# A change to a kernel

A Trainium2 kernel in raw Bass. Each change is traced through the code before it is run; then its result is given, and at the end why.

## The inputs

From the reference program:

~~~python
kernel_name = 'mk_xattn_ffn_d2_seqx_r4_91e8bc'
~~~

The reference program's inputs, by name, type and shape:

~~~text
x: float32 [4, 512, 512]
ctx_1024: float32 [4, 512, 256]
L0_xattn_in_proj_w: float32 [512, 256]
L0_xattn_conv_w: float32 [512, 1, 4]
L0_xattn_conv_b: float32 [512]
L0_xattn_x_proj_w: float32 [48, 512]
L0_xattn_dt_proj_w: float32 [512, 16]
L0_xattn_dt_proj_b: float32 [512]
L0_xattn_A_log: float32 [512, 16]
L0_xattn_D: float32 [512]
L0_ffn_Wr: float32 [512, 32]
L0_ffn_Wg: float32 [32, 512, 352]
L0_ffn_Wu: float32 [32, 512, 352]
L0_ffn_Wd: float32 [32, 352, 512]
L0_ffn_Wsg: float32 [512, 1408]
L0_ffn_Wsu: float32 [512, 1408]
L0_ffn_Wsd: float32 [1408, 512]
L0_ffn_Wse: float32 [512, 1]
L1_xattn_Wq: float32 [512, 512]
L1_xattn_bq: float32 [512]
L1_xattn_Wk: float32 [256, 512]
L1_xattn_bk: float32 [512]
L1_xattn_Wv: float32 [256, 512]
L1_xattn_bv: float32 [512]
L1_xattn_Wkv_dca: float32 [256, 1024]
L1_xattn_bkv_dca: float32 [1024]
L1_xattn_qn_w: float32 [32]
L1_xattn_qn_b: float32 [32]
L1_xattn_kn_w: float32 [32]
L1_xattn_kn_b: float32 [32]
L1_xattn_kn_dca_w: float32 [32]
L1_xattn_kn_dca_b: float32 [32]
L1_xattn_Wo: float32 [512, 512]
L1_xattn_bo: float32 [512]
L1_ffn_router_w: float32 [512, 32]
L1_ffn_router_bias: float32 [32]
L1_ffn_w_gate: float32 [32, 512, 256]
L1_ffn_w_up: float32 [32, 512, 256]
L1_ffn_w_down: float32 [32, 256, 512]
L1_ffn_sw_gate: float32 [512, 512]
L1_ffn_sw_up: float32 [512, 512]
L1_ffn_sw_down: float32 [512, 512]
~~~

## The kernel

This version passes the check below. Parts that the changes do not touch are left out, as marked.

~~~python
from contextlib import ExitStack
import numpy as np
import concourse.bass as bass
from concourse import mybir
F32 = mybir.dt.float32
BF16 = mybir.dt.bfloat16
I32 = mybir.dt.int32
ALU = mybir.AluOpType
ACT = mybir.ActivationFunctionType
AX_X = mybir.AxisListType.X
P = 128
B, S, H = 4, 512, 512
T = B * S
NT = T // P
# ... lines 15 to 21 left out
E = 32
# ... lines 23 to 27 left out
HALF = P // 2
NHALF1 = (T * K1 + E * (HALF - 1)) // HALF
NTILE1 = (NHALF1 + 1) // 2
NSLOT1 = NTILE1 * P
# ... lines 32 to 40 left out
NG = NH // HG
GW = HG * HD
ND = HG * DCA
# ... lines 44 to 50 left out
def hold(eng, sem, value, held):
    eng.wait_ge(sem, value)
    eng.sem_inc(held, 1)
class Pools:
    def __init__(self, nc, ctx):
        self.nc, self.ctx, self.sems, self.from0 = nc, ctx, [], []
    def sb(self, name, shape, dt=F32):
        return self.ctx.enter_context(self.nc.sbuf_tensor(name, shape, dt))
    def ps(self, name, shape):
        return self.ctx.enter_context(self.nc.psum_tensor(name, shape, F32))
# ... lines 61 to 66 left out
    def start_at_one(self):
        for i, s in enumerate(s for s in self.sems if s not in self.from0):
            (self.nc.gpsimd, self.nc.vector, self.nc.scalar, self.nc.sync)[i % 4].sem_inc(s, 1)
# ... lines 70 to 73 left out
def constants(nc, pl, c):
# ... lines 75 to 83 left out
    c["held"] = pl.sem("held")
    with ExitStack() as ctx, nc.Block() as block:
        own = lambda name, shape, dt=F32: ctx.enter_context(nc.sbuf_tensor(name, shape, dt))
        tri_all = own("tri_all", [P, P])
        idx_i = own("idx_i", [P, E], I32)
        tile_i = own("tile_i", [P, 3], I32)
        @block.gpsimd
        def _(pool):
# ... lines 92 to 96 left out
            pool.iota(idx_i[:, :], [[CAP, E]], base=1, channel_multiplier=0).then_inc(filled, 1)
            pool.iota(tile_i[:, :], [[1, 3]], base=0, channel_multiplier=3).then_inc(filled, 1)
            pool.wait_ge(filled, 7)
            pool.affine_select(out=c["ident"][:, :], in_=c["ident"][:, :], compare_op=ALU.not_equal, fill=1.0,
                               base=0, pattern=[[-1, P]], channel_multiplier=1).then_inc(made, 1)
            pool.affine_select(out=tri_all[:, :], in_=tri_all[:, :], compare_op=ALU.is_gt, fill=0.0,
                               base=0, pattern=[[1, P]], channel_multiplier=-1).then_inc(made, 1)
# ... lines 104 to 112 left out
def mamba_stage(nc, pl0, c, I, D, x):
    with ExitStack() as ctx:
        pl = Pools(nc, ctx)
        ctx.callback(pl.clear)
        RING = 4
        HB = TB // 2
# ... lines 119 to 153 left out
        sem = {n: pl.sem0("m_" + n) for n in (
            "win", "weights", "xin", "ctxin", "pad", "aexp", "aneg", "diag", "inproj", "xpadc", "conv", "u", "xproj",
            "xdc", "bcout", "bcin0", "bcin1", "bcin2", "bcin3", "dtmm", "abs", "relu", "exp", "onep", "corr", "ln",
            "soft", "dtsum", "dt", "du", "dA", "dBu", "scan", "hc", "dterm", "sum", "stats", "ve", "rs", "nb", "gate", "yz",
            "tr", "xadd", "zfill", "tap", "tapped")}
# ... lines 159 to 161 left out
        half = lambda h: slice(h * HB, (h + 1) * HB)
        FILLS = (T + P) // P + 1 + n_zero
        def convolved(b, t):
            return t + 1 if b == 0 else TB * b - HB + t + 1
        with nc.Block() as block:
# ... lines 167 to 206 left out
            def _(pool):
                def fill(i):
                    wide = bc(c["zeros"][:, :], 1, H // P)
                    if i <= (T + P) // P:
                        r = T + i * P
                        pool.dma_start(D["x0"][r:r + P, :].rearrange("p (c z) -> p c z", z=P), wide).then_inc(sem["zfill"], 16)
                    else:
                        r = (i - (T + P) // P - 1) * P
# ... lines 215 to 218 left out
                for it in range(N_IT):
# ... lines 220 to 223 left out
                    for h in range(2):
# ... lines 225 to 229 left out
                        pool.tensor_tensor(hc[:, it % 2, half(h), :], hs[:, it % 2, half(h), :],
# ... lines 231 to 233 left out
            def _(act):
# ... lines 235 to 292 left out
                def added(b, ts):
# ... lines 294 to 311 left out
                for it in range(N_IT):
                    b, n = it // NST, it % NST
                    if b > 0:
                        if n == 3:
                            added(b - 1, (0, 1))
                        if n == 4:
                            added(b - 1, (2, 3))
# ... lines 319 to 351 left out
            def _(dve):
# ... lines 353 to 416 left out
                def added(b, ts):
# ... lines 418 to 421 left out
                def core(it, halves=range(2)):
                    b, n, q = it // NST, it % NST, it % RING
                    dve.wait_ge(bcin[q], 32 * (it // RING + 1))
                    for h in halves:
                        if it > 0 or h > 0:
                            dve.wait_ge(sem["scan"], 2 * it + h)
                        dve.tensor_tensor(ps_b[:, :, :], du[:, b % 2, half(h), :], bc(bcst[:, q, 0, :], 1, HB), ALU.mult)\
# ... lines 429 to 433 left out
                        dve.tensor_tensor_scan(hs[:, it % 2, half(h), :].rearrange(flat),
                                               dA[:, it % 2, half(h), :].rearrange(flat),
# ... lines 436 to 461 left out
                added(B - 1, range(TB))
            @block.tensor
            def _(pe):
# ... lines 465 to 508 left out
                def turned(b, ls):
                    for lt in ls:
# ... lines 511 to 513 left out
                        elif b < B - 1:
# ... lines 515 to 583 left out
def select(dve, pause, step, ts, vals, m8, k, W, seg, gt, eq, cnt, cum):
# ... lines 585 to 593 left out
    step(dve.tensor_tensor(eq, vals, kth, ALU.is_equal))
    step(dve.tensor_reduce(cnt, gt, AX_X, ALU.add), wait=False)
# ... lines 596 to 600 left out
def route_stage(nc, c, I, D, x, L, route, ahead=None, out=None):
# ... lines 602 to 604 left out
    R = f"r{L}_"
# ... lines 606 to 609 left out
    with ExitStack() as ctx:
        pl = Pools(nc, ctx)
        ctx.callback(pl.clear)
        sb = lambda n, shape, dt=F32: pl.sb(R + n, shape, dt)
# ... lines 614 to 634 left out
        else:
# ... lines 636 to 639 left out
            base = sb("base", [P, E])
# ... lines 641 to 651 left out
        token_i = sb("token_i", [P, NT], I32)
# ... lines 653 to 655 left out
        if L == 1:
# ... lines 657 to 666 left out
            ti = sb("ti", [P, E], I32)
# ... lines 668 to 670 left out
            tei = sb("tei", [P, 3], I32)
# ... lines 672 to 678 left out
        sem = {n: pl.sem(R + n) for n in (
            "win", "winfirst", "wdin", "wrin", "stats", "ve", "rs", "xn", "tr", "xnT", "logits", "lgT", "back", "lg", "centred", "score", "gate",
            "chain", "sel", "pos", "idx", "idx0", "g", "u", "sg", "h", "down", "xadd", "eid", "eidout", "iota", "ones", "seg", "xout", "ahead")}
# ... lines 682 to 689 left out
        with nc.Block() as block:
            @block.sync
            def _(sp):
# ... lines 693 to 698 left out
                if L == 0:
# ... lines 700 to 703 left out
                    for b in range(B):
# ... lines 705 to 726 left out
                        if b == 2:
                            sp.wait_ge(sem["u"], 1 + B * FC)
                            load(A["row0"], D["xs0"][0:P, :])
# ... lines 730 to 736 left out
                else:
                    for a in range(2):
                        sp.dma_start(out[T + a * P:T + (a + 1) * P, :].rearrange("p (a z) -> p a z", z=P),
# ... lines 740 to 752 left out
            def _(pool):
# ... lines 754 to 762 left out
                pool.iota(token_i[:, :], [[P, NT]], base=1, channel_multiplier=1).then_inc(sem["iota"], 1)
# ... lines 764 to 766 left out
                for t in range(NT):
# ... lines 768 to 771 left out
                    for k in range(K):
# ... lines 773 to 777 left out
                        pool.indirect_dma_start(slots[:, :], bass.IndirectOffsetOnAxis(scat[:, t, k:k + 1], 0),
                                                xn[:, t, 0:XU], None, bounds_check=nslot - 1, oob_is_err=False)\
# ... lines 780 to 829 left out
            def _(dve):
# ... lines 831 to 837 left out
                def pause():
                    dve.sem_inc(c["held"], 1)
# ... lines 840 to 870 left out
                def slots_of(b, base1, between=None):
# ... lines 872 to 887 left out
                    for j in range(TB):
                        step(dve.tensor_tensor(hit[:, j, :, :], bc(slot[:, j, :], 1, K), bc(k8[:, j, 0:K], 2, E),
                                               ALU.is_equal), wait=j == TB - 1)
# ... lines 891 to 900 left out
                def first_slots(base1):
                    for t in range(TB):
# ... lines 903 to 907 left out
                        step(dve.tensor_tensor(one, bc(slot, 1, K), bc(kt[:, 0:K], 2, E), ALU.is_equal), wait=False)
# ... lines 909 to 936 left out
                dve.wait_ge(sem["iota"], 1 + 1)
# ... lines 938 to 945 left out
                else:
                    four = sb_[:, :, :].rearrange("p t (g i) -> p (t g) i", i=GR // 2)
                    for half in (range(0, NT // 2), range(NT // 2, NT)):
                        dve.wait_ge(sem["lg"], 1 + (half[-1] + 1) // TB)
                        at = slice(half[0], half[-1] + 1)
                        gat = slice(half[0] * GR, (half[-1] + 1) * GR)
# ... lines 952 to 963 left out
                        select(dve, pause, step, half, gs, m8, GSEL, GR, seg8, gm, geq, cnt, gcum)
                        step(dve.tensor_tensor(four[:, gat, :], four[:, gat, :],
                                               bc(gm[:, at, :].rearrange("p t g -> p (t g)"), 2, GR // 2), ALU.mult))
                        select(dve, pause, step, half, sb_, m8, K, E, seg, sel, eq, cnt, cum)
# ... lines 968 to 988 left out
                else:
                    step(dve.memset(ones_e[:, :], 1.0), wait=False)
                    step(dve.tensor_scalar(tf[:, :], ps_r[:, 0:E], 1.0, float(HALF - 1), ALU.max, ALU.add))
# ... lines 992 to 996 left out
                    step(dve.tensor_tensor(base[:, :], tcum[:, :], tf[:, :], ALU.subtract))
                    step(dve.tensor_scalar(base[:, :], base[:, :], float(HALF), 1.0, ALU.mult, ALU.add))
                    base1 = base
# ... lines 1000 to 1046 left out
            def _(pe):
                if L == 0:
                    pe.wait_ge(sem["wrin"], 1 + 16)
                def turn(b):
# ... lines 1051 to 1103 left out
                for b in range(B):
                    turn(b)
# ... lines 1106 to 1126 left out
def attention_tiles(pl, xnT, x):
# ... lines 1128 to 1136 left out
    a["row0"] = flat(3)[:, 0:XW]
# ... lines 1138 to 1163 left out
def expert_stage0(nc, c, I, D, x, A, first, xs):
    FR = F0 - 2 * P
    TILES = E // 2
    RING = 3
    XR = ROWS0
    HR = 3
    f3 = "p a b -> p (a b)"
    assert 2 * CAP == P
# ... lines 1172 to 1176 left out
    with ExitStack() as ctx:
        pl = Pools(nc, ctx)
        ctx.callback(pl.clear)
        W = first + [tile_views(pl.sb("e0_w2", [P, NT * XW]))]
        row = lambda t: A["row0"] if t == 0 else xs[:, t % XR, :]
# ... lines 1182 to 1186 left out
        yo = pl.sb("e0_yo", [P, RING, H])
        slot_i = pl.sb("e0_sloti", [P, TILES], I32)
        slot1 = pl.sb("e0_slot1", [P, TILES])
        spare_i = pl.sb("e0_sparei", [P, 1], I32)
        spare1 = pl.sb("e0_spare1", [P, 1])
# ... lines 1192 to 1196 left out
        dest = pl.sb("e0_dest", [P, RING, 1], I32)
# ... lines 1198 to 1212 left out
        sem = {n: pl.sem0("e0_" + n) for n in (
            "in0", "in1", "in2", "row0", "row1", "row2", "row3", "hin", "maskin", "tr", "xsT", "g", "u", "sg", "h", "htr", "hT",
            "down", "yo", "out", "preset", "iota", "named", "chosen", "rowed", "dest", "const", "ctxd", "meaned", "centred",
# ... lines 1216 to 1229 left out
        with nc.Block() as block:
            @block.sync
            def _(sp):
                def rows(t):
                    sp.dma_start(xs[:, t % XR, :], D["xs0"][t * P:(t + 1) * P, :]).then_inc(row_in[t % XR], 16)
                def fetch(t):
                    q = t % RING
                    if t >= RING:
                        sp.wait_ge(sem["down"], t - RING + 1)
                        sp.wait_ge(sem["dest"], t - RING + 1)
# ... lines 1240 to 1250 left out
            def _(pool):
                pool.iota(slot_i[:, :], [[P, TILES]], base=1, channel_multiplier=1).then_inc(sem["iota"], 1)
                pool.iota(spare_i[:, :], [[1, 1]], base=T + 1, channel_multiplier=1).then_inc(sem["iota"], 1)
                pool.memset(which[:, :], float(T + P)).then_inc(sem["const"], 1)
# ... lines 1255 to 1259 left out
                pool.affine_select(out=which[:, :], in_=which[:, :], compare_op=ALU.is_ge, fill=0.0, base=-CAP,
                                   pattern=[[0, 1]], channel_multiplier=1).then_inc(sem["iota"], 1)
                for m, top, width, span in ((mask_r, ND, HD, DCA), (mask_c, P, DCA, HD), (mask_b, P, HD, HD)):
                    pool.affine_select(out=m[0:top, :, :], in_=m[0:top, :, :], compare_op=ALU.is_ge, fill=0.0, base=0,
                                       pattern=[[-span, HG], [0, width]], channel_multiplier=1).then_inc(sem["const"], 1)
                for i, (m, top, width, span) in enumerate(((mask_r, ND, HD, DCA), (mask_c, P, DCA, HD), (mask_b, P, HD, HD))):
                    pool.wait_ge(sem["const"], 6 + i)
                    pool.affine_select(out=m[0:top, :, :], in_=m[0:top, :, :], compare_op=ALU.is_ge, fill=0.0, base=span - 1,
                                       pattern=[[span, HG], [0, width]], channel_multiplier=-1).then_inc(sem["const"], 1)
                def add(t):
                    pool.wait_ge(sem["yo"], t + 1)
                    if t > 0:
                        pool.wait_ge(sem["out"], 16 * t)
                    pool.indirect_dma_start(D["x0"][:, :], bass.IndirectOffsetOnAxis(dest[:, t % RING, 0:1], 0), yo[:, t % RING, :],
                                            None, bounds_check=2 * (T + P) - 1, oob_is_err=True, compute_op=ALU.add)\
# ... lines 1275 to 1296 left out
            def _(act):
# ... lines 1298 to 1302 left out
                def empty(t):
# ... lines 1304 to 1307 left out
                    act.wait_ge(sem["dest"], t + 1)
                    act.activation(yo[:, t % RING, :], ps_o[:, t % 2, :], ACT.Copy, scale=wrow[:, t % RING, :]).then_inc(sem["yo"], 1)
# ... lines 1310 to 1341 left out
            def _(dve):
# ... lines 1343 to 1355 left out
                def addressed(t):
# ... lines 1357 to 1360 left out
                    if t >= RING:
                        dve.wait_ge(sem["yo"], t - RING + 1)
                        dve.wait_ge(sem["out"], 16 * (t - RING + 1))
                    dve.scalar_tensor_tensor(out=mine[:, t % 2, :], in0=r[:, H + K0:H + 2 * K0], scalar=slot1[:, t:t + 1],
                                             in1=r[:, H:H + K0], op0=ALU.is_equal, op1=ALU.mult).then_inc(sem["named"], 1)
                    dve.scalar_tensor_tensor(out=pad[:, t % 2, :], in0=r[:, H + 2 * K0:H + 2 * K0 + 1], scalar=0.0,
                                             in1=spare1[:, :], op0=ALU.is_equal, op1=ALU.mult).then_inc(sem["named"], 1)
# ... lines 1368 to 1372 left out
                    dve.tensor_tensor(dest[:, q, :], row_f[:, t % 2, :], which[:, :], ALU.add).then_inc(sem["dest"], 1)
# ... lines 1374 to 1389 left out
                def head_in(name):
                    n = head_no[name]
                    landed(dve, name)
                    if n >= HR:
                        before = heads[n - HR]
                        landed(dve, (turn_of[before[0]], before[1]))
# ... lines 1396 to 1399 left out
                    dve.sem_inc(sem["cent"], 1)
# ... lines 1401 to 1431 left out
                dve.wait_ge(sem["iota"], 3)
                dve.tensor_copy(slot1[:, :], slot_i[:, :]).then_inc(sem["preset"], 1)
                dve.tensor_copy(spare1[:, :], spare_i[:, :]).then_inc(sem["preset"], 1)
# ... lines 1435 to 1469 left out
            def _(pe):
                half = lambda z: slice(z * CAP, (z + 1) * CAP)
# ... lines 1472 to 1480 left out
                def up(t):
# ... lines 1482 to 1485 left out
                    for ps, w, name in ((ps_g, "wg", "g"), (ps_u, "wu", "u")):
                        if t > 0:
                            pe.wait_ge(sem["sg"] if name == "g" else sem["h"], t)
                        for k in range(KH):
                            for z in range(2):
                                i = pe.matmul(ps[half(z), 0:F0], xsT[:, t % 2, k, half(z)], W[t % RING][w][:, z, k, :],
# ... lines 1492 to 1501 left out
                def down(t):
                    pe.wait_ge(sem["hT"], t + 1)
                    if t >= 2:
                        pe.wait_ge(sem["yo"], t - 1)
                    for f, m in chunks:
                        for z in range(2):
                            i = pe.matmul(ps_o[half(z), t % 2, :], hT[0:m, t % 2, f, half(z)], W[t % RING]["wd"][0:m, z, f, :],
# ... lines 1509 to 1511 left out
                def vacant(name):
                    assert number[name] == emitted[0], name
                    emitted[0] += 1
                    if number[name] >= 2:
                        pe.wait_ge(free[number[name] % 2], number[name] // 2)
                    return bank(name)
                def done(ins, name):
                    ins.then_inc(full[number[name] % 2], 1)
                def project(name, src, w, top=P):
                    at = vacant(name)
                    for k in range(KC):
                        i = pe.matmul(ps_a[0:top, at, :], src[k], w[:, k, :], start=k == 0, stop=k == KC - 1)
                    done(i, name)
                def key(j):
                    pe.wait_ge(sem["centred"], 2)
                    project(("K", j), [ctxT[:, k, j * P:(j + 1) * P] for k in range(KC)], wk)
                def turn_head(kind, j):
                    name = ("KDT" if kind == "KD" else "KT", j)
                    at = vacant(name)
                    n = head_no[kind, j]
                    pe.wait_ge(sem["hn"], n + 1)
                    top = B * DCA if kind == "KD" else P
                    for g in range(NG):
                        i = pe.transpose(ps_a[:, at, g * top:(g + 1) * top],
                                         hd[0:top, n % HR, g * HG:(g + 1) * HG, :].rearrange(f3), ident[0:top, 0:top])
                    done(i, name)
                def dca_key():
                    pe.wait_ge(sem["centred"], 4)
                    project(("KD", 0), [ctxd1[:, k, :, :].rearrange(f3) for k in range(KC)], wkd, B * DCA)
                def dca_value(a):
                    pe.wait_ge(sem["ctxd"], KC * HG)
                    project(("VD", a), [ctxd[:, k, 2 * a:2 * a + 2, :, :].rearrange("p b h s -> p (b h s)") for k in range(KC)], wvd)
                turn_rows(0)
                for t in range(TILES):
                    up(t)
                    if t + 1 < TILES:
                        turn_rows(t + 1)
                    if 1 <= t < 5:
                        key(t - 1)
                    if t == 5:
                        dca_key()
                    if 2 <= t < 6:
                        turn_head("K", t - 2)
                    if t == 6:
                        turn_head("KD", 0)
                        dca_value(0)
                    if t == 7:
                        dca_value(1)
                    turn_hidden(t)
                    down(t)
def expert_weights(sp, I, W, e, s, sem):
    for a, name in ((0, "wg1"), (1, "wu1")):
        sp.dma_start(W["wgu"][:, s, :, a * F1:(a + 1) * F1], I[name][bass.ds(e, 1), :, :]
                     .rearrange("o (p k) f -> p (o k) f", k=KH)).then_inc(sem, 16)
    sp.dma_start(W["wd"][:, s, :, :], I["wd1"][bass.ds(e, 1), :, :]
                 .rearrange("o (p c) n -> p (o c) n", c=F1 // P)).then_inc(sem, 16)
def expert_stage1(nc, c, I, D, x, ends, W, out):
    with ExitStack() as ctx:
        pl = Pools(nc, ctx)
        ctx.callback(pl.clear)
        NW = F1 // P
        RING = RING1
        OUT = 2 * RING
        assert E % RING == 0
        assert AHEAD == RING - 1
        wgu, wd = W["wgu"], W["wd"]
        assert OUT == 2 * RING
        GROUPS = -(-NTILE1 // RING)
        DQ = 32
        NQ = P // DQ
        RECW = 2 * K1 + 1
        xs = pl.sb("e1_xs", [P, 2, RING * NQ, P])
        rec = pl.sb("e1_rec", [P, 2, RING, XW - H])
        xsT = pl.sb("e1_xsT", [P, 2, KH, P])
        sg = pl.sb("e1_sg", [P, 2, F1])
        h = pl.sb("e1_h", [P, 2, F1])
        hT = pl.sb("e1_hT", [P, 2, NW, P])
        yo = pl.sb("e1_yo", [P, OUT, H])
        cgu = pl.sb("e1_cgu", [P, 2, KH, 2 * F1])
        cd = pl.sb("e1_cd", [P, 2, NW, H])
        ids = pl.sb("e1_ids", [1, 2 * NTILE1], I32)
        slot_i = pl.sb("e1_sloti", [P, NTILE1], I32)
        slot1 = pl.sb("e1_slot1", [P, NTILE1])
        spare_i = pl.sb("e1_sparei", [P, 2], I32)
        spare1 = pl.sb("e1_spare1", [P, 2])
# ... lines 1597 to 1602 stand in the diff
        pad = pl.sb("e1_pad", [HALF, 2, 2])
        dest = pl.sb("e1_dest", [HALF, OUT, 2], I32)
        ps_g = pl.ps("e1_psg", [P, 2, 512])
        ps_h = pl.ps("e1_psh", [P, 2, 512])
        ps_o = pl.ps("e1_pso", [P, 2, 512])
        sem = {n: pl.sem("e1_" + n) for n in ("ids", "w0", "w1", "w2", "w3", "ready", "xsT", "gu", "sg", "h",
                                              "htr", "hT", "down", "yo", "added", "preset", "iota", "named", "chosen", "dest",
                                              "apart", "after", "cgu", "cd")}
        landed = [sem[f"w{s}"] for s in range(RING)]
        rows_in = [pl.sem0(f"e1_rows{r}") for r in range(2)]
        rec_in = [pl.sem0(f"e1_rec{r}") for r in range(2)]
        out_of = [pl.sem0(f"e1_out{lane}") for lane in range(2)]
        half = lambda s: slice(s * HALF, (s + 1) * HALF)
        ROUNDS = -(-NTILE1 // RING)
        LAST = NTILE1 - (ROUNDS - 1) * RING
# ... lines 1618 to 1624 stand in the diff
            def _(sp):
                sp.dma_start(ids[0:1, :], D["expert"][0:2 * NTILE1, :].rearrange("n o -> o n")).then_inc(sem["ids"], 16)
                def announce(s, turn):
                    hold(sp, landed[s], 1 + 48 * (turn + (1 if s >= AHEAD else 0)), c["held"])
                    sp.sem_inc(sem["ready"], 1)
                def refill(e, q):
                    last = sp.value_load(ends[0:1, bass.ds(e, 1)], min_val=0, max_val=NTILE1)
                    hold(sp, sem["down"], 1 + last, c["held"])
                    s = (q + RING - 1) % RING
                    expert_weights(sp, I, W, e + RING - 1, s, landed[s])
                for s in range(AHEAD):
                    announce(s, 0)
                with sp.Fori(0, E // RING - 1) as i:
                    for q in range(RING):
                        refill(i * RING + q, q)
                        announce((q + AHEAD) % RING, i + (1 if q > 0 else 0))
                refill(E - RING, 0)
                announce(AHEAD, E // RING - 1)
            @block.gpsimd
# ... lines 1644 to 1671 stand in the diff
                    for q in range(OUT):
                        add(i * OUT + q, q, i)
                for q in range(REST):
                    add((TURNS - 1) * OUT + q, q, TURNS - 1)
                pool.wait_ge(out_of[0], 16 * NTILE1)
                pool.wait_ge(out_of[1], 16 * NTILE1)
            @block.scalar
            def _(act):
                def gate(t, q):
                    act.wait_ge(sem["gu"], 1 + t + 1)
                    act.wait_ge(sem["h"], 1 + t)
                    act.activation(sg[:, q % 2, :], ps_g[:, q % 2, 0:F1], ACT.Silu).then_inc(sem["sg"], 1)
                def empty(t, q, first=False):
                    act.wait_ge(sem["down"], 1 + t + 1)
                    if not first:
                        act.wait_ge(sem["added"], 1 + t - OUT + 1)
# ... lines 1688 to 1695 stand in the diff
                def load_rec(row0, r):
                    act.dma_start(rec[:, r, :, 0:RECW], D["xs1"][bass.ds(row0, RING * P), H:H + RECW]
                                  .rearrange("(u p) w -> p u w", p=P)).then_inc(rec_in[r], 16)
                    act.dma_start(token[:, r, :, :], D["xs1"][bass.ds(row0, RING * P), H + 2 * K1:H + RECW + 1]
                                  .rearrange("(v p) w -> p v w", p=HALF)).then_inc(rec_in[r], 16)
                def copied(t, q):
                    e = act.value_load(ids[0:1, bass.ds(2 * t + 1, 1)], min_val=0, max_val=E - 1)
                    hold(act, sem["ready"], 1 + e + 1, c["held"])
# ... lines 1704 to 1713 stand in the diff
                    load_rows(r * RING * P, r)
                    load_rec(r * RING * P, r)
                act.wait_ge(sem["ids"], 1 + 16)
                copied(0, 0)
                copied(1, 1)
                for t in range(OUT):
                    gate(t, t)
                    if t > 1:
                        reload(t, t)
                    if t > 0:
# ... lines 1724 to 1729 stand in the diff
                    gate(OUT + q, q)
                    reload(OUT + q, q)
                    empty(OUT + q - 1, q - 1)
                    copied(OUT + q + 2, q)
                with act.Fori(2, TURNS - 1) as i:
                    for q in range(OUT):
                        gate(i * OUT + q, q)
                        reload(i * OUT + q, q)
                        empty(i * OUT + q - 1, q + OUT - 1)
                        copied(i * OUT + q + 2, q)
# ... lines 1740 to 1746 stand in the diff
                        copied(t + 2, q)
                empty(NTILE1 - 1, REST - 1)
            @block.vector
            def _(dve):
                def turned_rows(t, q, n, first=False):
                    if q % RING == 0:
                        dve.wait_ge(rows_in[q // RING % 2], 16 * NQ * n)
                    if not first:
                        dve.wait_ge(sem["gu"], 1 + t - 1)
                    part = slice(q % RING * NQ, (q % RING + 1) * NQ)
                    dve.transpose(xsT[:, q % 2, :, :].rearrange("p k (s j) -> p k s j", j=DQ),
                                  xs[:, q // RING % 2, part, :].rearrange("p s (i k) -> p k s i", k=KH)).then_inc(sem["xsT"], 1)
                def turned_hidden(t, q):
                    dve.wait_ge(sem["htr"], 1 + t + 1)
                    dve.tensor_copy(hT[:, q % 2, :, :], ps_h[:, q % 2, 0:NW * P].rearrange("p (c s) -> p c s", s=P))\
                       .then_inc(sem["hT"], 1)
                def product(t, q):
                    dve.wait_ge(sem["sg"], 1 + t + 1)
                    dve.tensor_tensor(h[:, q % 2, :], ps_g[:, q % 2, F1:], sg[:, q % 2, :], ALU.mult).then_inc(sem["h"], 1)
                def copied(t, q):
                    e = dve.value_load(ids[0:1, bass.ds(2 * t + 1, 1)], min_val=0, max_val=E - 1)
                    hold(dve, sem["ready"], 1 + e + 1, c["held"])
                    if not (isinstance(t, int) and t < 2):
                        dve.wait_ge(sem["down"], 1 + t - 1)
                    dve.tensor_copy(cd[:, q % 2, :, :], wd[:, bass.ds(e % RING, 1), :, :].rearrange("p o k n -> p (o k) n"))\
                       .then_inc(sem["cd"], 1)
                def addressed(t, q, n):
                    row = rec[:, q // RING, q % RING, :]
                    word = token[:, q // RING, q % RING * 2:q % RING * 2 + 2, 0]
                    if q % RING == 0:
                        dve.wait_ge(rec_in[q // RING], 32 * n)
                    if not (isinstance(t, int) and t < OUT):
                        dve.wait_ge(sem["yo"], 1 + t - OUT + 1)
                        dve.wait_ge(sem["added"], 1 + t - OUT + 1)
                    dve.scalar_tensor_tensor(out=mine[:, q % 2, :], in0=row[:, K1:2 * K1], scalar=slot1[:, bass.ds(t, 1)],
                                             in1=row[:, 0:K1], op0=ALU.is_equal, op1=ALU.mult).then_inc(sem["named"], 1)
                    dve.scalar_tensor_tensor(out=pad[:, q % 2, :], in0=word, scalar=0.0,
                                             in1=spare1[0:HALF, :], op0=ALU.is_equal, op1=ALU.mult)\
                       .then_inc(sem["named"], 1)
                    dve.wait_ge(sem["named"], 1 + 2 * (t + 1))
                    dve.tensor_reduce(wrow[:, q, :], mine[:, q % 2, :], AX_X, ALU.add).then_inc(sem["chosen"], 1)
                    dve.scalar_tensor_tensor(out=dest[:, q, :], in0=pad[:, q % 2, :], scalar=-1.0, in1=word,
                                             op0=ALU.add, op1=ALU.add).then_inc(sem["dest"], 1)
                def a_round(i, first=False, last=False):
                    for q in range(REST if last else OUT):
                        t = i * OUT + q
                        if not (last and q == REST - 1):
                            turned_rows(t + 1, q + 1, i + (q + 1) // OUT + 1)
                        if not (first and q == 0):
                            turned_hidden(t - 1, q + OUT - 1)
                        product(t, q)
# ... lines 1798 to 1810 stand in the diff
                copied(0, 0)
                a_round(0, first=True)
                with dve.Fori(1, TURNS - 1) as i:
                    a_round(i)
                a_round(TURNS - 1, last=True)
                turned_hidden(NTILE1 - 1, REST - 1)
            @block.tensor
            def _(pe):
                def expert_of(t):
                    e = pe.value_load(ids[0:1, bass.ds(2 * t, 1)], min_val=0, max_val=E - 1)
                    hold(pe, sem["ready"], 1 + e + 1, c["held"])
                    return e
                def up(t, q, e):
                    pe.wait_ge(sem["xsT"], 1 + t + 1)
                    pe.wait_ge(sem["cgu"], 1 + t + 1)
                    for k in range(KH):
                        for s in range(2):
                            w = cgu[:, q % 2, k, :] if s else wgu[:, bass.ds(e % RING, 1), k, :]
                            j = pe.matmul(ps_g[half(s), q % 2, :], xsT[:, q % 2, k, half(s)], w, start=k == 0, stop=k == KH - 1,
                                          tile_position=(0, s * HALF), skip_group_check=True)
                    j.then_inc(sem["gu"], 1)
                def turn_hidden(t, q):
                    pe.wait_ge(sem["h"], 1 + t + 1)
                    for a in range(NW):
                        j = pe.transpose(ps_h[:, q % 2, a * P:(a + 1) * P], h[:, q % 2, a:F1:NW], c["ident"][:, :])
                    j.then_inc(sem["htr"], 1)
                def down(t, q, first=False):
                    e = pe.value_load(ids[0:1, bass.ds(2 * t, 1)], min_val=0, max_val=E - 1)
                    pe.wait_ge(sem["hT"], 1 + t + 1)
                    pe.wait_ge(sem["cd"], 1 + t + 1)
                    if not first:
                        pe.wait_ge(sem["yo"], 1 + t - 1)
                    for a in range(NW):
                        for s in range(2):
                            w = cd[:, q % 2, a, :] if s else wd[:, bass.ds(e % RING, 1), a, :]
                            j = pe.matmul(ps_o[half(s), q % 2, :], hT[:, q % 2, a, half(s)], w, start=a == 0, stop=a == NW - 1,
                                          tile_position=(0, s * HALF), skip_group_check=True)
                    j.then_inc(sem["down"], 1)
                def a_round(i, first=False, last=False):
                    for q in range(LAST if last else RING):
                        t = i * RING + q
                        e = expert_of(t)
                        if not (first and q == 0):
                            turn_hidden(t - 1, q + RING - 1)
                        up(t, q, e)
                        if not (first and q == 0):
                            down(t - 1, q + RING - 1, first and q == 1)
                pe.wait_ge(sem["ids"], 1 + 16)
                a_round(0, first=True)
                with pe.Fori(1, ROUNDS - 1) as i:
                    a_round(i)
                a_round(ROUNDS - 1, last=True)
                turn_hidden(NTILE1 - 1, LAST - 1)
                down(NTILE1 - 1, LAST - 1)
def attention_stage(nc, c, I, D, x, A, ln1, wr1, bias1):
    NQ = NG * TB
    LEAD = 5
    NU = B * NQ
    KT = S2 - (TB - 1) * P
    XBK = 6
    SLOTS = TB
    f3 = "p a b -> p (a b)"
    order = [("XT", 0, 0), ("XT", 0, 1), ("Q", 0, 0), ("Q", 0, 1), ("XT", 0, 2), ("V", 0, 0), ("QT", 0, 0), ("Q", 0, 2),
             ("XT", 0, 3), ("V", 0, 1), ("QT", 0, 1), ("Q", 0, 3), ("V", 0, 2), ("QT", 0, 2), ("V", 0, 3), ("QT", 0, 3),
             ("M", 0, 0), ("M", 0, 1), ("AT", 0, 0)]
    for b in range(B):
        now = lambda *names: [(n, b, j) for n, j in names]
        old = lambda *names: [(n, b - 1, j) for n, j in names] if b > 0 else []
        new = lambda *names: [(n, b + 1, j) for n, j in names] if b + 1 < B else []
        late = lambda *names: now(*names) if b > 0 else []
        order += old(("PV", 3), ("DC", 3)) + now(("SD", 0)) + new(("K", 0))
        order += now(("SD", 1)) + new(("K", 1)) + late(("V", 0), ("V", 1))
        order += now(("M", 2)) + new(("KT", 0), ("K", 2)) + late(("V", 2))
        order += late(("V", 3)) + new(("KT", 1)) + now(("AT", 1)) + new(("K", 3), ("XT", 0)) + now(("PD", 0), ("SUM", 0))
        order += now(("PV", 0), ("DC", 0)) + new(("KT", 2), ("Q", 0))
        order += new(("XT", 1), ("KT", 3), ("Q", 1))
        order += now(("M", 3)) + new(("XT", 2), ("Q", 2), ("QT", 0))
        order += new(("XT", 3)) + now(("AT", 2)) + new(("Q", 3), ("QT", 1)) + now(("PD", 1), ("SUM", 1))
        order += now(("PV", 1), ("DC", 1)) + new(("QT", 2))
        order += old(("WO", 0)) + new(("QT", 3))
# ... lines 1891 to 1908 left out
    with ExitStack() as ctx:
        pl = Pools(nc, ctx)
        ctx.callback(pl.clear)
        sb = lambda n, shape, dt=F32: pl.sb("a_" + n, shape, dt)
        HR = 3
# ... lines 1914 to 1945 left out
        sem = {n: pl.sem0("a_" + n) for n in (
            "win", "wvin", "ctx0", "ctx1", "summed", "meaned", "vefirst", "rsfirst",
            "stats", "ve", "rs", "xn", "full0", "full1", "free0", "free1", "cent", "sq", "var", "root", "rstd", "hn",
            "sdmax", "sdsub", "sdexp", "sdsum", "sdinv",
            "pd", "zfill", "s1", "max", "s2", "exp", "add", "acc", "recip", "scaledo", "bias", "last", "lastve", "lastrs", "router")}
# ... lines 1951 to 1966 left out
        with nc.Block() as block:
            @block.sync
            def _(sp):
# ... lines 1970 to 1976 left out
                for j in range(TB):
                    sp.dma_start(x[:, j, :], D["x0"][j * P:(j + 1) * P, :]).then_inc(tile_in[j], 16)
                    sp.dma_start(acc[:, j, :], D["x0"][T + P + j * P:T + P + (j + 1) * P, :]).then_inc(tile_in[j], 16)
# ... lines 1980 to 1989 left out
                assert NSLOT1 % (B * P) == 0
                for b in range(B):
# ... lines 1992 to 1994 left out
                    with sp.Fori(0, NSLOT1 // (B * P)) as i:
                        slots = D["xs1"][bass.ds((b * (NSLOT1 // (B * P)) + i) * P, P), :]
# ... lines 1997 to 2002 left out
            def _(pool):
# ... lines 2004 to 2032 left out
                            .then_inc(sem["add"], 1)
# ... lines 2034 to 2036 left out
                        pool.wait_ge(sem["add"], TB * G + a + 1)
# ... lines 2038 to 2044 left out
                for b in range(1, B):
                    pool.wait_ge(xin[b], 16)
                    rows = D["x0"][T + P + b * S:T + P + (b + 1) * S, :].rearrange("(t p) h -> p t h", p=P)
                    pool.dma_start(x[:, b * TB:(b + 1) * TB, :], rows, accum_op=ALU.add).then_inc(xsum[b], 16)
                biased(0)
                for i in range(NU):
                    b, n, G = i // NQ, i % NQ, i // TB
# ... lines 2052 to 2079 left out
            def _(act):
# ... lines 2081 to 2090 left out
                def keys(b, j):
                    name = ("KT", b, j)
                    landed(act, name)
                    if b >= 2:
                        act.wait_ge(sem["s2"], HG * NQ * (b - 1))
# ... lines 2096 to 2128 left out
                def turned_d(b, g):
                    name = ("PD", b, g)
                    G = NG * b + g
                    half = slice(ND * (b % 2), ND * (b % 2) + ND)
# ... lines 2133 to 2135 left out
                    emptied(act.activation(pdT[half, G % 2, :], ps[half, bank(name), :], ACT.Copy), name)
# ... lines 2137 to 2167 left out
                for i in range(NU):
                    b, n = i // NQ, i % NQ
# ... lines 2170 to 2231 left out
            def _(dve):
# ... lines 2233 to 2272 left out
                def head_in(name):
                    h = head_no[name]
                    landed(dve, name)
                    if h >= HR:
                        before = head_order[h - HR]
                        landed(dve, (turn_of[before[0]], before[1], before[2]))
# ... lines 2279 to 2282 left out
                    dve.sem_inc(sem["cent"], 1)
# ... lines 2284 to 2300 left out
                def dca_scores(b, a):
# ... lines 2302 to 2313 left out
                    dve.sem_inc(sem["sdsub"], 1)
# ... lines 2315 to 2350 left out
                    dve.bn_stats(st1[:, j, :], x[:, b * TB + j, :]).then_inc(sem["last"], 1)
                def spread(b):
                    dve.wait_ge(sem["last"], 2 * TB * b + TB)
                    for j in range(TB):
                        dve.bn_aggr(ln1[:, b * TB + j, 0:2], st1[:, j, :]).then_inc(sem["last"], 1)
                    dve.wait_ge(sem["last"], 2 * TB * (b + 1))
# ... lines 2357 to 2394 left out
                for i in range(NU):
                    b, n = i // NQ, i % NQ
# ... lines 2397 to 2504 left out
            def _(pe):
                ident = c["ident"]
                emitted = [0]
                def room(name):
                    assert number[name] == emitted[0], (name, order[emitted[0]])
# ... lines 2510 to 2578 left out
                def turn_d(b, g):
                    name = ("PD", b, g)
                    at = room(name)
                    half = ND * (b % 2)
                    pe.wait_ge(sem["pd"], b + 1)
                    for j in range(TB):
                        i = pe.matmul(ps[half:half + ND, at, j * P:(j + 1) * P], sd[:, j, g, :], ident[:, :],
                                      start=True, stop=True, skip_group_check=True, tile_position=(0, half))
                    done(i, name)
                def scores(i):
                    if i >= NU:
                        return
                    b, g, j = i // NQ, i % NQ // TB, i % TB
# ... lines 2592 to 2607 left out
                def shifted_scores(i):
                    b, g, a = i // NQ, i % NQ // TB, i % TB
# ... lines 2610 to 2648 left out
                def weigh_d(b, g):
                    name = ("DC", b, g)
                    at = room(name)
                    half = slice(ND * (b % 2), ND * (b % 2) + ND)
                    taken(pe, ("PD", b, g))
                    done(pe.matmul(ps[:, at, :], dv[half, b // 2, g, :], pdT[half, (NG * b + g) % 2, :], start=True, stop=True), name)
# ... lines 2655 to 2679 left out
                for i in range(NU):
                    b, n = i // NQ, i % NQ
# ... lines 2682 to 2769 left out
def program(nc, I, out, upto=9):
    with ExitStack() as ctx:
        pl = Pools(nc, ctx)
        D = {"bc": nc.dram_tensor("bc_rows", (B * 2 * NST, S), F32).ap(),
             "xs0": nc.dram_tensor("slots_in0", (NSLOT0, XW), F32).ap(),
             "xs1": nc.dram_tensor("slots_in1", (NSLOT1, XW), F32).ap(),
             "x0": nc.dram_tensor("x_after0", (2 * (T + P), H), F32).ap(),
             "expert": nc.dram_tensor("tile_expert", (3 * P, 1), I32).ap()}
# ... lines 2778 to 2781 left out
        scat0 = pl.sb("scat0", [P, NT, K0], I32)
# ... lines 2783 to 2785 left out
        with ExitStack() as held:
            shared = Pools(nc, held)
            xnT0 = shared.sb("r0_xnT", [P, B, KH, S])
            A = attention_tiles(shared, xnT0, x)
            with ExitStack() as early:
                held0 = Pools(nc, early)
# ... lines 2792 to 2805 left out
        if upto >= 5:
            route1 = {"ln": ln1, "wr": wr1, "bias": bias1, "scat": pl.sb("scat1", [P, NT, K1], I32), "ends": pl.sb("ends", [1, 1 + E], I32)}
# ... lines 2808 to 2813 left out
        with nc.Block() as block:
            @block.sync
            def _(sp):
                sp.dma_start(out[0:T, :].rearrange("(t p) h -> p t h", p=P), x[:, :, :]).then_inc(stored, 16)
                sp.wait_ge(stored, 16)
def layouts(a):
    f = np.ascontiguousarray
    col = lambda v: f(v.reshape(TB, P).T)
    i = {"x": f(a["x"].reshape(T, H)), "ctxT": f(a["ctx_1024"].reshape(T, DM).T),
         "in_projT": f(a["L0_xattn_in_proj_w"].T), "x_projT": f(a["L0_xattn_x_proj_w"].T),
         "dt_projT": f(a["L0_xattn_dt_proj_w"].T), "conv_w": f(a["L0_xattn_conv_w"].reshape(H, CONV)),
# ... lines 2825 to 2839 left out
    i["bvcols"] = f(np.concatenate([i["bkv"][0, H:].reshape(NG, P).T, i["bkvd"][0, H:].reshape(NG, P).T], 1))
# ... lines 2841 to 2843 left out
def kernel(**inputs):
# ... lines 2845 to 2848 left out
    I = {k: nc.dram_tensor("in_" + k, v.shape, mybir.dt.from_np(v.dtype), kind="ExternalInput").ap()
         for k, v in host.items()}
    out = nc.dram_tensor("out_x", (T + 2 * P, H), F32, kind="ExternalOutput").ap()
    program(nc, I, out)
    r = run_bass_kernel_spmd(nc, [{"in_" + k: v for k, v in host.items()}], core_ids=[0])
    return r.results[0]["out_x"][0:T].reshape(B, S, H)
~~~

## The check

Each version is built for the chip and then run in the instruction-level simulator with its race detector on. The run must end, and the outputs must be finite and agree with the reference within bounds. A version can fail by a data race, a semaphore race, a deadlock, NaN or inf, wrong values, a read of memory that it has not written, or a refusal by the build. The simulator fills memory that was never written with NaN and refuses most reads of bytes that still belong to an earlier tile.

## Change 1, to the kernel above

~~~diff
--- before.py
+++ after.py
@@ -1597,6 +1597,8 @@
         apart = pl.sb("e1_apart", [1, 2 * NTILE1], I32)
         after_i = pl.sb("e1_afteri", [1, 2 * NTILE1], I32)
         after = pl.sb("e1_after", [1, 2 * NTILE1], I32)
+        within_i = pl.sb("e1_withini", [1, NTILE1], I32)
+        within = pl.sb("e1_within", [1, NTILE1], I32)
         token = pl.sb("e1_token", [HALF, 2, RING * 2, 2])
         mine = pl.sb("e1_mine", [P, 2, K1])
         wrow = pl.sb("e1_wrow", [P, OUT, 1])
@@ -1618,7 +1620,7 @@
         assert 1 < LAST <= RING
         TURNS = -(-NTILE1 // OUT)
         REST = NTILE1 - (TURNS - 1) * OUT
-        assert 1 < REST <= OUT and NTILE1 % RING == 0
+        assert 1 < REST <= OUT and NTILE1 % RING == 0 and OUT % 2 == 0
         pl.start_at_one()
         with nc.Block() as block:
             @block.sync
@@ -1644,28 +1646,39 @@
             def _(pool):
                 pool.iota(slot_i[:, :], [[P, NTILE1]], base=1, channel_multiplier=1).then_inc(sem["iota"], 1)
                 pool.iota(spare_i[:, :], [[HALF, 2]], base=T + 1, channel_multiplier=1).then_inc(sem["iota"], 1)
-                pool.iota(after_i[:, :], [[16, NTILE1], [16, 2]], base=-16, channel_multiplier=0).then_inc(sem["iota"], 1)
-                pool.wait_ge(sem["after"], 1 + 1)
+                pool.iota(after_i[:, :], [[32, NTILE1 // 2], [32, 2], [0, 2]], base=-32, channel_multiplier=0).then_inc(sem["iota"], 1)
+                pool.iota(within_i[:, :], [[32, NTILE1 // 2], [0, 2]], base=0, channel_multiplier=0).then_inc(sem["iota"], 1)
+                pool.wait_ge(sem["after"], 1 + 2)
+                def scatter(q, s):
+                    pool.indirect_dma_start(out[:, :], bass.IndirectOffsetOnAxis(dest[:, q, s:s + 1], 0), yo[half(s), q, :], None,
+                                            bounds_check=T + 2 * P - 1, oob_is_err=True, compute_op=ALU.add)\
+                        .then_inc(out_of[q % 2], 16)
                 def add(t, q, turn):
-                    head = isinstance(turn, int) and turn == 0 and q == 0
-                    landed_before = 16 * OUT * turn + 16 * q
+                    own, other = out_of[q % 2], out_of[1 - q % 2]
+                    early = isinstance(turn, int) and turn == 0 and q < 3
+                    own_before = 16 * OUT * turn + 32 * (q // 2)
+                    others_before = 16 * OUT * turn + 32 * ((q + 1) // 2)
                     hold(pool, sem["yo"], 1 + t + 1, c["held"])
-                    for s in range(2):
-                        if head and s == 0:
-                            before = None
-                        elif (head and s == 1) or (isinstance(turn, int) and turn == 0 and q == 1 and s == 0):
-                            before = 16
-                        else:
-                            before = pool.value_load(after[0:1, bass.ds(2 * t + s, 1)], min_val=16, max_val=16 * NTILE1)
-                        if before is not None:
-                            hold(pool, out_of[1 - s], before, c["held"])
-                        if not head:
-                            hold(pool, out_of[s], landed_before, c["held"])
-                            if s == 1:
-                                pool.sem_inc(sem["added"], 1)
-                        pool.indirect_dma_start(out[:, :], bass.IndirectOffsetOnAxis(dest[:, q, s:s + 1], 0), yo[half(s), q, :], None,
-                                                bounds_check=T + 2 * P - 1, oob_is_err=True, compute_op=ALU.add)\
-                            .then_inc(out_of[s], 16)
+                    if early:
+                        if q > 1:
+                            hold(pool, own, own_before, c["held"])
+                        if q > 0:
+                            hold(pool, other, others_before, c["held"])
+                    else:
+                        apart_first = pool.value_load(after[0:1, bass.ds(2 * t, 1)], min_val=32, max_val=16 * NTILE1)
+                        hold(pool, own, own_before, c["held"])
+                        hold(pool, other, apart_first, c["held"])
+                    if not (isinstance(turn, int) and turn == 0 and q < 2):
+                        pool.sem_inc(sem["added"], 1)
+                    scatter(q, 0)
+                    if early:
+                        hold(pool, own, own_before + 16, c["held"])
+                    else:
+                        apart_second = pool.value_load(after[0:1, bass.ds(2 * t + 1, 1)], min_val=32, max_val=16 * NTILE1)
+                        hold(pool, other, apart_second, c["held"])
+                        first_landed = pool.value_load(within[0:1, bass.ds(t, 1)], min_val=32, max_val=16 * NTILE1)
+                        hold(pool, own, first_landed, c["held"])
+                    scatter(q, 1)
                 for q in range(OUT):
                     add(q, q, 0)
                 with pool.Fori(1, TURNS - 1) as i:
@@ -1688,8 +1701,8 @@
                     act.wait_ge(sem["dest"], 1 + t + 1)
                     act.activation(yo[:, q % OUT, :], ps_o[:, q % 2, :], ACT.Copy, scale=wrow[:, q % OUT, :])\
                        .then_inc(sem["yo"], 1)
-                def load_rows(row0, r):
-                    for a in range(NQ):
+                def load_rows(row0, r, pieces=range(NQ)):
+                    for a in pieces:
                         act.dma_start(xs[a * DQ:(a + 1) * DQ, r, :, :],
                                       D["xs1"][bass.ds(row0, RING * P), a * P:(a + 1) * P].rearrange("(s j) c -> j s c", j=DQ))\
                            .then_inc(rows_in[r], 16)
@@ -1704,10 +1717,15 @@
                     act.activation(cgu[:, q % 2, :, :], wgu[:, bass.ds(e % RING, 1), :, :].rearrange("p o k n -> p (o k) n"),
                                    ACT.Copy).then_inc(sem["cgu"], 1)
                 def reload(t, q):
-                    if q % RING == RING - 2:
+                    place = q % RING
+                    if place == RING - 2:
                         hold(act, sem["xsT"], 1 + t + 2, c["held"])
-                        load_rows((t + RING + 2) * P, q // RING)
-                    if q % RING == 1:
+                        load_rows((t + RING + 2) * P, q // RING, (0, 1))
+                    if place == RING - 1:
+                        load_rows((t + RING + 1) * P, q // RING, (2,))
+                    if place == 0:
+                        load_rows((t + RING) * P, 1 - q // RING, (3,))
+                    if place == 1:
                         hold(act, sem["dest"], 1 + t - 1, c["held"])
                         load_rec((t + RING - 1) * P, 1 - q // RING)
                 for r in range(2):
@@ -1724,6 +1742,7 @@
                         empty(t - 1, t - 1, first=True)
                     copied(t + 2, t)
                 gate(OUT, 0)
+                reload(OUT, 0)
                 empty(OUT - 1, OUT - 1, first=True)
                 copied(OUT + 2, 0)
                 for q in range(1, OUT):
@@ -1740,7 +1759,7 @@
                 for q in range(REST):
                     t = (TURNS - 1) * OUT + q
                     gate(t, q)
-                    if q == 1:
+                    if q < 2:
                         reload(t, q)
                     empty(t - 1, q + OUT - 1)
                     if q < REST - 2:
@@ -1798,13 +1817,15 @@
                         addressed(t, q, i + 1)
                         if not (last and q == REST - 1):
                             copied(t + 1, q + 1)
-                dve.wait_ge(sem["iota"], 1 + 3)
+                dve.wait_ge(sem["iota"], 1 + 4)
                 dve.tensor_copy(slot1[:, :], slot_i[:, :]).then_inc(sem["preset"], 1)
                 dve.tensor_copy(spare1[:, :], spare_i[:, :]).then_inc(sem["preset"], 1)
                 dve.wait_ge(sem["ids"], 1 + 16)
                 dve.tensor_tensor(apart[:, 1:], ids[:, 1:], ids[:, 0:2 * NTILE1 - 1], ALU.not_equal).then_inc(sem["apart"], 1)
                 dve.wait_ge(sem["apart"], 1 + 1)
-                dve.scalar_tensor_tensor(out=after[:, 1:], in0=apart[:, 1:], scalar=16.0, in1=after_i[:, 1:],
+                dve.scalar_tensor_tensor(out=after[:, 1:], in0=apart[:, 1:], scalar=32.0, in1=after_i[:, 1:],
+                                         op0=ALU.mult, op1=ALU.add).then_inc(sem["after"], 1)
+                dve.scalar_tensor_tensor(out=within[:, :], in0=apart[:, 1::2], scalar=16.0, in1=within_i[:, :],
                                          op0=ALU.mult, op1=ALU.add).then_inc(sem["after"], 1)
                 dve.wait_ge(sem["preset"], 1 + 2)
                 turned_rows(0, 0, 1, first=True)
~~~

### Trace

1. The hunks in order.
 - New SBUF tiles `within_i` and `within`, [1, NTILE1] I32. The assert gains `OUT % 2 == 0`.
 - Pool: `after_i` gets a new pattern and `within_i` is filled. The `after` wait goes to 1+2. `scatter` increments `out_of[q % 2]` (tile parity) instead of `out_of[s]` (half). `added` is raised at another point.
 - Activation queue: `load_rows` is cut into pieces (0,1), (2,), (3,). `reload(OUT, 0)` is added, and the last round reloads at q 0 and 1.
 - Vector: the `iota` wait goes to 1+4, `after` is scaled by 32, and `within` is computed from `apart[:, 1::2]`.

2. Constants. Four weight semaphores w0 to w3 give RING = 4, so OUT = 8. NTILE1 is a multiple of 4, so NTILE1 // 2 is exact. The `after_i` pattern has N/2 * 2 * 2 = 2N elements and `within_i` has N, which match the shapes.

3. Are the tables written before they are read? Pool issues four iotas on `iota`, and Vector waits for 1+4. `apart[:, 1:]` is written and `apart` is waited for; `1::2` takes indices 1, 3, ..., 2N-1, all written, N of them. Two increments of `after` meet 1+2. Index 0 of `after` stays unwritten, but loads begin at t = 3, index 6. The operands are int32 in SBUF at partition 0, with a strided read, which Vector may take. This closes.

4. Are the thresholds right? For t = 2m + r, `after_i` is 32m + 32r - 32.
 - t = 3: 32, or 64 if apart. The other parity has tiles 0 and 2, so 64 is full.
 - t = 4: 32 or 64, with tiles 1 and 3 on the other side.
 - t = N-1: at most 16N, equal to max_val.
 - `within[3]` is 32 or 48, with `own_before` 32. The last is at most 16N - 16. Every value is at least 32.
 - The final waits of 16 * NTILE1 equal N/2 tiles of 32 on each semaphore.
 Bounds and totals agree.

5. Can one semaphore with two DMAs in flight pass a wait too early? The Trainium skill's DMA page warns of partial counts from a later DMA. A wait for 32k is the full sum of everything issued there. A wait for own + 16 comes while only the first half of the tile is in flight on `own`. A threshold of 32(k-1) on `other` was already met as tile t-1's `own_before`. No ambiguous count arises.

6. Does `added` still mean what the consumers need? It is first raised at t = 2, after `own` reaches 32 (tile 0 landed). At tile t it becomes t-1 above its start: tiles up to t-2 of the same parity are held now, and t-3 was held one tile earlier. `empty(t)` and `addressed(t)` need tile t-8 landed, so pool must reach tile t-6, which needs only `yo` of t-6, issued earlier. There is neither an early overwrite nor a cycle.

7. Row pieces. At t = 2 pieces 0 and 1 load tile 8's group into buffer 0 after `xsT` passes tile 3. At t = 3 piece 2 has row0 = (3+5)P = 8P, buffer 0. At t = 4 piece 3 has row0 = 8P, buffer 1-1 = 0. Four increments of 16 make 64 per group. At t = 8 the added call loads 12P into buffer 1, finishing the pieces begun at 6 and 7. In the last round q = 0 completes the group whose first pieces came from the round before. Vector needs that group four tiles later, and the piece is issued before. This closes.

8. Which scatters can now be in flight together? Before, each half waited `hold(pool, out_of[s], landed_before)`, so (t, s) always followed the landing of (t-1, s); only neighbours with equal experts overlapped. Now, with ids equal, (t, 0) waits for tile t-2 on `own` and tile t-3 on `other`. (t-1, 0), (t-1, 1), (t, 0) and (t, 1) can all be outstanding.

9. Do real tokens overlap? Within one expert the tokens are distinct. If (t-1, 0) has another expert than (t-1, 1), `within` forces its landing before (t-1, 1) issues, and (t, 0) issues later. Real rows are safe.

10. Do padding rows overlap? `pad` uses `spare1[0:HALF, :]`, filled by the unchanged `iota(spare_i, [[HALF, 2]], base=T + 1, channel_multiplier=1)`. With a zero word, dest is T + 64s + p. That is one set of rows for each half, not for each tile: (t-1, 0) and (t, 0) address the same rows T..T+63 if both hold padding.

11. Can both hold padding under one expert? An expert's own padding is confined to its last half, which the next real half differs from. But NHALF1 = (T*K1 + 32*63)//64 is a worst case. Each expert wastes on average about half a half-tile, about 16 halves of 64 over 32 experts against some 31 reserved. About 15 halves, several whole tiles, remain all padding. Their expert word is filled in lines left out, but `value_load` bounds it to E-1 and the ready and refill order needs it non-decreasing, so a constant tail is indicated.

12. Trip in that tail: apart = 0 at 2t-1, 2t and 2t+1. Tile t-1 issues both halves with no wait for its first. Tile t waits `own` 32*(t//2) and `other` one tile short, then issues (t, 0) onto T..T+63 while (t-1, 0) may not have landed. `hold(sem["yo"])` orders nothing between DMAs. The skill's DMA page says DMAs are unordered without a completion wait, and that an accumulating DMA needs the earlier DMA's semaphore. Nothing supplies it. The same goes for (t-1, 1) and (t, 1) on T+64..T+127. The added values are zero and the rows are dropped from the result, so the numbers would not show it.

13. Weighing. Tables, counts, `added` and row pieces close. The unordered accumulates onto shared spare rows stand open. Whether they show depends on the detector resolving indirect rows and on the hidden tail values; the separate spare rows per half suggest that such rows matter. The forecast is a data race in `out` at the all-padding tiles.

Verdict before the run: it fails with a data race (chance of passing: 36 in 100).

### Result

The version failed with a data race.

~~~text
RaceCondition: Single-core race (core 0)
READ(out_x) without proper synchronization with prior op WRITE(out_x) that updates e1_out0 to 2192, but this READ only waited on e1_out0 >= 2176 since its last clear or decrement (4644 increments before that are not counted). Both are SDMA packets (numbered per (queue, engine) ring, over the whole run, in the order their producers registered them): prior is packet #533 on SWDGE queue 0 (qPoolDynamic) engine 5; current is packet #535 on SWDGE queue 0 (qPoolDynamic) engine 5: same ring (engine 5), but no packet from #533 up to (not including) #535 carries DMB, and a bit on the later packet itsel [cut]
Prior Instruction I-14323 :  PL DMACopy out=[dt.float32@out_x_set:[[512, 2304], [1, 512]]] in=[dt.float32@e1_yo_set:[[4096, 64], [1, 512]], dt.int32@e1_dest_set:[[16, 64], [1, 1]], R[Pool_val_2303_14321]] queue=qPoolDynamic mode=Copy oob_is_err=True cce_op=AluOpType.add single_packet=False ant_dge_precooked=False  update:S[e1_out0]+=16
Current Instruction I-14367 :  PL DMACopy out=[dt.float32@out_x_set:[[512, 2304], [1, 512]]] in=[dt.float32@e1_yo_set+512:[[4096, 64], [1, 512]], dt.int32@e1_dest_set+2:[[16, 64], [1, 1]], R[Pool_val_2303_14365]] queue=qPoolDynamic mode=Copy oob_is_err=True cce_op=AluOpType.add single_packet=False ant_dge_precooked=False  update:S[e1_out1]+=16
~~~

## Trying a fix

Step 12 found this. The prior I-14323 is (t-1, 0): q 0, `e1_out0` to 2192 = 32*68 + 16, tile 136. The current I-14367 is (137, 0), waiting only for 2176. Both likely add to padding rows T..T+63; each tile parity needs its own spare rows.

~~~diff
--- before.py
+++ after.py
@@ -1593,6 +1593,6 @@
         slot_i = pl.sb("e1_sloti", [P, NTILE1], I32)
         slot1 = pl.sb("e1_slot1", [P, NTILE1])
-        spare_i = pl.sb("e1_sparei", [P, 2], I32)
-        spare1 = pl.sb("e1_spare1", [P, 2])
+        spare_i = pl.sb("e1_sparei", [P, 4], I32)
+        spare1 = pl.sb("e1_spare1", [P, 4])
         apart = pl.sb("e1_apart", [1, 2 * NTILE1], I32)
         after_i = pl.sb("e1_afteri", [1, 2 * NTILE1], I32)
@@ -1646,5 +1646,5 @@
             def _(pool):
                 pool.iota(slot_i[:, :], [[P, NTILE1]], base=1, channel_multiplier=1).then_inc(sem["iota"], 1)
-                pool.iota(spare_i[:, :], [[HALF, 2]], base=T + 1, channel_multiplier=1).then_inc(sem["iota"], 1)
+                pool.iota(spare_i[:, :], [[HALF, 4]], base=T + 1, channel_multiplier=1).then_inc(sem["iota"], 1)
                 pool.iota(after_i[:, :], [[32, NTILE1 // 2], [32, 2], [0, 2]], base=-32, channel_multiplier=0).then_inc(sem["iota"], 1)
                 pool.iota(within_i[:, :], [[32, NTILE1 // 2], [0, 2]], base=0, channel_multiplier=0).then_inc(sem["iota"], 1)
@@ -1801,5 +1801,5 @@
                                              in1=row[:, 0:K1], op0=ALU.is_equal, op1=ALU.mult).then_inc(sem["named"], 1)
                     dve.scalar_tensor_tensor(out=pad[:, q % 2, :], in0=word, scalar=0.0,
-                                             in1=spare1[0:HALF, :], op0=ALU.is_equal, op1=ALU.mult)\
+                                             in1=spare1[0:HALF, q % 2 * 2:q % 2 * 2 + 2], op0=ALU.is_equal, op1=ALU.mult)\
                        .then_inc(sem["named"], 1)
                     dve.wait_ge(sem["named"], 1 + 2 * (t + 1))
~~~

Odd tiles now pad into T+128..T+255, even tiles into T..T+127, and tile t-2 has landed by the wait on `own`. The highest row, T+255, meets `bounds_check=T + 2 * P - 1`. Route stage 1 writes both spare blocks of `out` beforehand, though its completion wait is left out. Two tiles grow by 8 bytes per partition. All scatters keep their overlap and no count changes, so the remaining risk is a second race that this one hid. Chance of passing: 87 in 100.

The patched version passed the check.

The pass confirms that the destinations of zero words were the shared rows; the try's "likely" rested on left-out lines that fill the tail. The patch cures the fault for the check and keeps the waits, counts and overlap, at 8 more bytes per partition in each of two tiles. The four edits were run together, not on a chip. `expert_stage0` needs no like mend: its `add` waits for `16 * t`.

## Why change 1 failed

The Trainium skill's DMA page asks for the earlier DMA's semaphore before an accumulate touches the same bytes. Before the change `hold(pool, out_of[s], landed_before, c["held"])` gave equal halves of neighbouring tiles that order. With `out_of[q % 2]`, unordered neighbours need disjoint rows. The page says overlapping accumulates can lose an addition; here the rows are spare and `[0:T]` drops them, so by the code a chip's result would be unharmed (not run).

On a chip. Only the checker objects to this; by the code and the pages no harm to the result on a chip follows (not run).

The trace in hindsight. Steps 8, 10 and 12 decided it, and they hold. Step 11 rested on an average of padding and on left-out expert words. The runs support it: the pair met late in the stage had equal experts, and separate spare rows were enough to pass. They also settle step 13's doubt whether the detector resolves indirect rows, since the patched version leaves every wait as it was. Step 12's second pair, (t-1, 1) and (t, 1), is not in the message; the patched version separates it too, because its columns differ by parity for both halves.

To carry over. When completion semaphores for accumulating scatters are regrouped, list which pairs lose their wait, then compare their destination rows including the padding rows, not only the real tokens. A pair that can still share a row needs either an order, such as a completion wait, or rows of its own.
